# A change to a kernel

A Trainium2 kernel in raw Bass. Each change is traced through the code before it is run; then its result is given, and at the end why.

## The inputs

From the reference program:

~~~python
kernel_name = 'mk_xattn_ffn_d1_seqx_r8_d83af4'
~~~

The reference program's inputs, by name, type and shape:

~~~text
x: float32 [64, 64, 256]
ctx_2048: float32 [64, 64, 256]
mask_BxS2_ik0: int32 [64, 64]
L0_xattn_Wq: float32 [256, 256]
L0_xattn_bq: float32 [256]
L0_xattn_Wk: float32 [256, 256]
L0_xattn_bk: float32 [256]
L0_xattn_Wv: float32 [256, 256]
L0_xattn_bv: float32 [256]
L0_xattn_Wo: float32 [256, 256]
L0_xattn_bo: float32 [256]
L0_xattn_ln_gamma: float32 [256]
L0_xattn_ln_beta: float32 [256]
L0_xattn_residual_scale: float32 []
L0_ffn_norm_w: float32 [256]
L0_ffn_w_gv: float32 [2048, 256]
L0_ffn_w_out: float32 [256, 1024]
~~~

## The kernel

This version passes the check below. Parts that the changes do not touch are left out, as marked.

~~~python
from contextlib import ExitStack
import numpy as np
import concourse.bass as bass
from concourse import mybir
ALU = mybir.AluOpType
ACT = mybir.ActivationFunctionType
AX = mybir.AxisListType
F32 = mybir.dt.float32
BF16 = mybir.dt.bfloat16
F32R = mybir.dt.float32r
I32 = mybir.dt.int32
I16 = mybir.dt.int16
P = 128
BATCH, SEQ, D = 64, 64, 256
HEADS, HD = 16, 16
HIDDEN = 1024
TOKENS = BATCH * SEQ
GROUP = 512
GROUPS = TOKENS // GROUP
TILES = GROUP // P
KC = D // P
HC = HIDDEN // P
HPC = HEADS // KC
VS = HD + 1
EPS = 1e-5
QB = 127.0
SCORE_CLIP = 50.0
EXP_HIGH = float(np.exp(np.float64(SCORE_CLIP)))
EXP_LOW = float(np.exp(np.float64(-SCORE_CLIP)))
PROBS_EPS = 1e-8
ROUND = 1.5 * 2.0 ** 23
SCORE_BANK = (0, 1, 2)
WEIGH_BANK = (1, 2, 0, 1)
X_BANK, AV_BANK, Q_BANK, O_BANK, K_BANK, V_BANK = (2, 0), (2, 0), (1, 1), (2, 0), (2, 0), (1, 2)
def nth(step, per_step, i):
    return step * per_step + i + 1
def build_program(nc, x, ctxT, maskT, wqT, wkT, wvT, woT, bqc, bkc, bvc, bo, gamma, beta, rscale,
                  norm_w, wgvT, woutT, ident, out):
    stack = ExitStack()
    with stack:
        def sb(name, shape, dtype=F32):
            return stack.enter_context(nc.sbuf_tensor(name, shape, dtype))
        def sem(name):
            return stack.enter_context(nc.semaphore(name))
# ... lines 45 to 47 left out
        w_out8 = sb("w_out8", [P, HC, D], BF16)
        wraw = sb("wraw", [P, KC, 2 * HIDDEN])
        wraw2 = sb("wraw2", [P, HC, D])
        eye = sb("eye", [P, P])
        eye16 = sb("eye16", [P, P], BF16)
# ... lines 53 to 115 left out
        h_floor = sb("h_floor", [P, TILES])
        res_t = sb("res_t", [P, TILES, D])
        z8 = sb("z8", [P, TILES, D], I16)
        z8T = sb("z8T", [P, KC, GROUP], BF16)
        sg = sb("sg", [P, 2, GROUP])
        h_t = wraw[:, 0, :].rearrange("p (b a n) -> p b a n", b=2, a=2)
        hmax = sb("hmax", [P, 2])
        hm = sb("hm", [P, 2])
        hq = sb("hq", [P, 2])
        hd = sb("hd", [P, 2])
        h8 = sb("h8", [P, 2, HIDDEN], I16)
        h8T = sb("h8T", [P, HC, P], BF16)
        y_t = wraw2[:, TILES:2 * TILES, :]
        bank = [stack.enter_context(nc.psum_tensor(f"bank{i}", [P, GROUP], F32)) for i in range(3)]
        gv_ps = stack.enter_context(nc.psum_tensor("gv_ps", [P, 2, 2, GROUP], F32))
        ffn_ps = stack.enter_context(nc.psum_tensor("ffn_ps", [P, GROUP], F32))
        x_early = [[gv_ps[:, i, c, :] for c in range(KC)] for i in (0, 1)]
        q_early = [[gv_ps[:, i, c, :] for c in range(KC)] for i in (1, 0)]
        ffn16 = ffn_ps[:, :].bitcast(BF16)
        ffn_int = ffn_ps[:, :].bitcast(I16)
        loaded_proj, loaded_rest = sem("loaded_proj"), sem("loaded_rest")
        loaded_wffn = [sem(f"loaded_wffn{part}") for part in range(KC + 1)]
        x_loaded, ctx_loaded, xb_loaded = sem("x_loaded"), sem("ctx_loaded"), sem("xb_loaded")
        chain = sem("chain")
        wsum_ready, wtot_ready, wround_ready, wtern_ready = (sem(n) for n in ("wsum_ready", "wtot_ready", "wround_ready", "wtern_ready"))
        bvrep_ready, wobv_ready = sem("bvrep_ready"), sem("wobv_ready")
        pool_set, qbd_zeroed, vbd_set, eye16_ready = sem("pool_set"), sem("qbd_zeroed"), sem("vbd_set"), sem("eye16_ready")
# ... lines 143 to 157 left out
            sem(n) for n in ("stats3_done", "mv3_done", "sq3_done", "root3_done", "norm3_ready"))
        z_ready, zmax_ready, zscale_done, cg_ready, floor_done = (
            sem(n) for n in ("z_ready", "zmax_ready", "zscale_done", "cg_ready", "floor_done"))
        z8_ready, z8T_ready, z8T_copied = (sem(n) for n in ("z8_ready", "z8T_ready", "z8T_copied"))
        res_ready, gv_ready, silu_ready, h_ready = (sem(n) for n in ("res_ready", "gv_ready", "silu_ready", "h_ready"))
        hmax_ready, hscale_done, h8_ready = (sem(n) for n in ("hmax_ready", "hscale_done", "h8_ready"))
        h8T_ready, h8T_copied, y_ps_ready, y_ready = (sem(n) for n in ("h8T_ready", "h8T_copied", "y_ps_ready", "y_ready"))
        hd_ready, norm1_ready, res_scale_ready, bounds_ready, means_ready, table_ready = (
            sem(n) for n in ("hd_ready", "norm1_ready", "res_scale_ready", "bounds_ready", "means_ready", "table_ready"))
        stored = sem("stored")
        stood_dve, stood_pool = sem("stood_dve"), sem("stood_pool")
        x_v = x.rearrange("(g t p) d -> g p t d", t=TILES, p=P)
        out_v = out.rearrange("(g t p) d -> g p t d", t=TILES, p=P)
        ctx_v = ctxT.rearrange("(c p) (g n) -> p c g n", p=P, n=GROUP)
        N_PROJ, N_REST = 6, 8
        block = stack.enter_context(nc.Block())
        def steps(eng, first_step, step):
            first_step()
            for k in range(1, GROUPS - 2):
                step(k, True, True, True, True)
            step(GROUPS - 2, True, True, True, False)
            step(GROUPS - 1, True, True, False, False)
            step(GROUPS, False, True, False, False)
        def starts(k):
            return isinstance(k, int) and k == 0
        def low_part(queue, whole, parts, c, done):
            queue.tensor_tensor(parts[1][:, c, :], whole[:, c, :], parts[0][:, c, :].bitcast(F32), ALU.subtract).then_inc(done, 1)
        @block.sync
        def _(sp):
            def load_x(k):
                sp.dma_start(x_t[:, :, :], x_v[k]).then_inc(x_loaded, 16)
            def load_xb(k):
                sp.dma_start(xb[:, :, :], x_v[k]).then_inc(xb_loaded, 16)
            def load_ctx(k):
                for c in range(KC):
                    sp.dma_start(ctx_t[:, c, :], ctx_v[:, c, k, :]).then_inc(ctx_loaded, 16)
# ... lines 194 to 215 left out
            def spread_q(k, c):
                sp.wait_ge(q_copied, nth(k, KC, c))
                if c == 0 and starts(k):
                    sp.wait_ge(qbd_zeroed, 1)
                elif c == 0:
                    sp.wait_ge(scores_ready, nth(k - 1, 8, 7))
                for h in range(HPC):
                    sp.dma_start(q_bd[HD * h:HD * h + HD, c, h, :],
                                 qT[HD * h:HD * h + HD, c, :]).then_inc(q_spread[c], 16)
            def store(k, t):
                sp.wait_ge(y_ready, nth(k, TILES, t))
                sp.dma_start(out_v[k - 1][:, t, :], y_t[:, t, :]).then_inc(stored, 16)
            def step(k, attend, feed, ahead, far):
                if far:
                    sp.wait_ge(xh_ready, nth(k + 1, TILES, TILES - 1))
                    load_x(k + 2)
                if ahead:
                    sp.wait_ge(ctx_split, nth(k, KC, 1))
                    load_ctx(k + 1)
                if attend and not starts(k):
                    sp.wait_ge(x1_ready, nth(k - 1, TILES, TILES - 1))
                    load_xb(k)
                for t in range(TILES):
                    if ahead and t < KC:
                        spread_q(k + 1, t)
                    if feed:
                        store(k, t)
            for c in range(KC):
                spread_q(0, c)
            steps(sp, lambda: step(0, True, False, True, True), step)
            sp.wait_ge(stored, 16 * TILES * (GROUPS + 1))
        @block.gpsimd
        def _(pool):
            def stand():
                pool.sem_inc(stood_pool, 1)
# ... lines 251 to 269 left out
            def feed_scales(k):
                tt = nc.gpsimd.tensor_tensor
                pool.wait_ge(zscale_done, nth(k, 2, 0))
                tt(cg[:, :], zd[:, :], cs[:, :], ALU.mult).then_inc(cg_ready, 1)
                pool.wait_ge(cg_ready, nth(k, 1, 0))
                tt(cg_inv[:, :], cg[:, :], c_neg[:, :], ALU.pow).then_inc(floor_done, 1)
                tt(cgo[:, :], cg[:, :], c_out[:, :], ALU.mult).then_inc(floor_done, 1)
                pool.wait_ge(floor_done, nth(k, 3, 1))
                tt(h_floor[:, :], cg_inv[:, :], c_eps[:, :], ALU.mult).then_inc(floor_done, 1)
            def down_scale(k, t):
                c = slice(t % 2, t % 2 + 1)
                pool.wait_ge(hscale_done, nth(k, 2 * TILES, 2 * t))
                nc.gpsimd.tensor_tensor(hd[:, c], hm[:, c], cgo[:, t:t + 1], ALU.mult).then_inc(hd_ready, 1)
            def tops(k):
                if not starts(k):
                    pool.wait_ge(probs_ready, nth(k - 1, 3, 2))
                    pool.wait_ge(last_probs_ready, nth(k - 1, 2, 1))
                stand()
                nc.gpsimd.tensor_copy(top[:, :], top_all[:, bass.ds(k * TILES, TILES)]).then_inc(top_ready, 1)
# ... lines 289 to 295 left out
            def split_ctx(k):
                pool.wait_ge(ctx_high, nth(k, KC, 1))
                for c in range(KC):
                    low_part(nc.gpsimd, ctx_t, ctx_2, c, ctx_split)
# ... lines 300 to 303 left out
            def residual(k):
                pool.wait_ge(xb_loaded, 16 * (k + 1))
                stand()
                for t in range(TILES):
                    ins = nc.gpsimd.tensor_tensor(xb[:, t, :], xb[:, t, :], beta_b[:, :], ALU.add)
                ins.then_inc(xb_ready, 1)
# ... lines 310 to 342 left out
            def step(k, attend, feed, ahead, far):
                if attend:
                    tops(k)
                if feed:
                    feed_norm(k)
                    feed_scales(k)
                if attend:
                    clip_last(k)
                if ahead:
                    split_ctx(k + 1)
                if far:
                    ahead_norm(k + 2)
                if feed:
                    down_scale(k, 0)
                if ahead:
                    split_x(k + 1)
                if feed:
                    down_scale(k, 1)
                if attend:
                    residual(k)
                if feed:
                    down_scale(k, 2)
                    down_scale(k, 3)
                if attend:
                    out_norm(k)
# ... lines 368 to 375 left out
            steps(pool, first_step, step)
        @block.tensor
        def _(pe):
            for done, n in ((z8T_ready, 1), (gv_ready, 16), (h8T_ready, TILES), (y_ps_ready, TILES)):
                pe.sem_inc(done, n)
            def output_bias():
                pe.wait_ge(bvrep_ready, 1)
                for c in range(KC):
                    mm = nc.tensor.matmul(ffn_ps[:, 0:D], bv_rep[:, c, :], w_o[:, c, :], start=c == 0, stop=c == KC - 1)
                mm.then_inc(wobv_ready, 1)
            def weight_sums():
                pe.wait_ge(wsum_ready, KC + 1)
# ... lines 388 to 390 left out
            def x_turn(k, c, where=None):
                if where is None:
                    where = bank[X_BANK[c]]
                    pe.wait_ge(exp_done, nth(k - 1, 8, 5 + c))
                for t in range(TILES):
                    if c == 0:
                        pe.wait_ge(xh_ready, nth(k, TILES, t))
                    mm = nc.tensor.transpose(where[:, t * P:(t + 1) * P], xh[:, t, c * P:(c + 1) * P], eye[:, :])
                mm.then_inc(xT_ready, 1)
# ... lines 400 to 406 left out
            def project(c, w, src, where, done, split=None):
                three_passes(where[:, :], lambda a, i: w[a][:, i, c * P:(c + 1) * P], lambda b, i: src[b][:, i, :], split).then_inc(done, 1)
            def q_project(k, c, where=None):
                if starts(k):
                    pe.wait_ge(x_high, KC)
                else:
                    pe.wait_ge(x_split, nth(k, KC, 1))
                if where is None:
                    where = bank[Q_BANK[c]]
                    if c == 0:
                        pe.wait_ge(av_ready, nth(k - 1, TILES, 3))
                    else:
                        pe.wait_ge(q_copied, nth(k, KC, 0))
                project(c, w_q2, xhT_2, where, q_ready, x_split if starts(k) else None)
            def k_project(k, c):
                if c == 0:
                    pe.wait_ge(ctx_split, nth(k, KC, 1))
                if not starts(k):
                    pe.wait_ge(d_ready, nth(k - 1, TILES, 2 * c + 1))
                project(c, w_k2, ctx_2, bank[K_BANK[c]], k_ready)
            def v_project(k, half):
                if half == 1:
                    pe.wait_ge(k_copied, nth(k, KC, 0))
                else:
                    pe.wait_ge(q_copied, nth(k, KC, 1))
                    if not starts(k):
                        pe.wait_ge(av_ready, nth(k - 1, TILES, 3))
                for j in range(2):
                    t = 2 * half + j
                    mm = three_passes(bank[V_BANK[half]][:, j * D:(j + 1) * D],
                                      lambda a, i: ctx_2[a][:, i, t * P:(t + 1) * P], lambda b, i: w_v2[b][:, i, :])
                mm.then_inc(v_ready, 1)
            def scores(k, u):
                t, c = divmod(u, KC)
                if u == 0:
                    pe.wait_ge(k_copied, nth(k, KC, 1))
                if u < KC:
                    pe.wait_ge(q_spread[c], 16 * HPC * (k + 1))
                if u in (1, 2):
                    pe.wait_ge(v_copied, nth(k, 2, u - 1))
                if u >= 3:
                    pe.wait_ge(exp_done, nth(k, 8, u - 3))
                for e in range(2):
                    s = 2 * t + e
                    mm = nc.tensor.matmul(bank[SCORE_BANK[u % 3]][e * SEQ:(e + 1) * SEQ, :], kT[:, c, s * SEQ:(s + 1) * SEQ],
                                          q_bd[:, c, :, s * SEQ:(s + 1) * SEQ], start=True, stop=True)
                mm.then_inc(scores_ready, 1)
            def weigh(k, t, ahead):
                if t < 3:
                    pe.wait_ge(probs_ready, nth(k, 3, t))
                else:
                    pe.wait_ge(last_probs_ready, nth(k, 2, 1))
                if t == 0:
                    pe.wait_ge(exp_done, nth(k, 8, 7))
                elif t < 3 and ahead:
                    pe.wait_ge(xT_copied, nth(k + 1, KC, t - 1))
                elif t == 3:
                    pe.wait_ge(av_ready, nth(k, TILES, 0))
                if t == 0:
                    pe.wait_ge(v_copied, nth(k, 2, 1))
                where = bank[WEIGH_BANK[t]][:, 0:2 * HPC * VS].rearrange("p (e h j) -> p e h j", e=2, h=HPC)
                for h in range(HPC):
                    for c in range(KC):
                        for half in range(2):
                            row = c * SEQ + half * 32
                            mm = nc.tensor.matmul(where[row:row + 32, :, h, :],
                                                  probs[:, c * HPC + h, t, half * 32:half * 32 + 32],
                                                  v_bd[:, t, c * HPC + h, :], start=True, stop=True, tile_position=(0, row))
                mm.then_inc(weighed, 1)
            def av_turn(k, half):
                pe.wait_ge(av_ready, nth(k, TILES, 2 * half + 1))
                for j in range(2):
                    t = 2 * half + j
                    for e in range(2):
                        where = bank[AV_BANK[half]][:, j * D:(j + 1) * D].rearrange("p (c e s) -> p e c s", c=KC, e=2)
                        mm = nc.tensor.transpose(where[:, e], av[:, t, e * HPC:(e + 1) * HPC, :].rearrange("p h d -> p (h d)"), eye[:, :])
                mm.then_inc(avT_ready, 1)
            def o_project(k, half):
                pe.wait_ge(avT_copied, nth(k, 2, half))
                for j in range(2):
                    t = 2 * half + j
                    for c in range(KC):
                        mm = nc.tensor.matmul(bank[O_BANK[half]][:, j * D:(j + 1) * D], avT[:, t, c, :], w_o[:, c, :],
                                              start=c == 0, stop=c == KC - 1)
                mm.then_inc(o_ready, 1)
            def z_turn(k):
                if isinstance(k, int) and k == 1 or not isinstance(k, int):
                    pe.wait_ge(wtern_ready, 3)
                    pe.wait_ge(eye16_ready, 1)
                pe.wait_ge(y_ready, nth(k - 1, TILES, TILES - 1))
                pe.wait_ge(z8_ready, nth(k, TILES, TILES - 1))
                for c in range(KC):
                    for t in range(TILES):
                        mm = nc.tensor.transpose(ffn16[:, c * GROUP + t * P:c * GROUP + (t + 1) * P],
                                                 z8[:, t, c * P:(c + 1) * P].bitcast(BF16), eye16[:, :])
                mm.then_inc(z8T_ready, 1)
            def gate_value(k, t):
                for half in range(2):
                    if t == 0 and half == 0:
                        pe.wait_ge(z8T_copied, nth(k, 1, 0))
                    n = 2 * t + half - 2
                    pe.wait_ge(h_ready, nth(k, 8, n) if n >= 0 else nth(k - 1, 8, 8 + n))
                    for part in (1, 0):
                        at = part * HIDDEN + half * GROUP
                        for i in range(KC):
                            mm = nc.tensor.matmul(gv_ps[:, half, part, :], z8T[:, i, t * P:(t + 1) * P],
                                                  w_gv8[:, i, at:at + GROUP], start=i == 0, stop=i == KC - 1)
                        mm.then_inc(gv_ready, 1)
            def h_turn(k, t):
                pe.wait_ge(h8_ready, nth(k, TILES, t))
                if t > 0:
                    pe.wait_ge(y_ready, nth(k, TILES, t - 1))
                for i in range(HC):
                    mm = nc.tensor.transpose(ffn16[:, i * P:(i + 1) * P], h8[:, t % 2, i * P:(i + 1) * P].bitcast(BF16), eye16[:, :])
                mm.then_inc(h8T_ready, 1)
            def down(k, t):
                pe.wait_ge(h8T_copied, nth(k, TILES, t))
                for i in range(HC):
                    mm = nc.tensor.matmul(ffn_ps[:, 0:D], h8T[:, i, :], w_out8[:, i, :], start=i == 0, stop=i == HC - 1)
                mm.then_inc(y_ps_ready, 1)
            def step(k, attend, feed, ahead, far):
                if attend:
                    for u in range(8):
                        scores(k, u)
                if feed:
                    z_turn(k)
                if ahead:
                    x_turn(k + 1, 0)
                    x_turn(k + 1, 1)
                if feed:
                    gate_value(k, 0)
                if attend:
                    weigh(k, 0, ahead)
                    weigh(k, 1, ahead)
                    weigh(k, 2, ahead)
                if feed:
                    gate_value(k, 1)
                if attend:
                    weigh(k, 3, ahead)
                    av_turn(k, 0)
                if feed:
                    h_turn(k, 0)
                    gate_value(k, 2)
                    down(k, 0)
                if attend:
                    av_turn(k, 1)
                if ahead:
                    q_project(k + 1, 0)
                if feed:
                    h_turn(k, 1)
                    gate_value(k, 3)
                    down(k, 1)
                if ahead:
                    q_project(k + 1, 1)
                if attend:
                    o_project(k, 0)
                if feed:
                    h_turn(k, 2)
                if attend:
                    o_project(k, 1)
                if feed:
                    down(k, 2)
                if ahead:
                    k_project(k + 1, 0)
                    k_project(k + 1, 1)
                if feed:
                    h_turn(k, 3)
                if ahead:
                    v_project(k + 1, 0)
                if feed:
                    down(k, 3)
                if ahead:
                    v_project(k + 1, 1)
# ... lines 580 to 610 left out
        def _(act):
            act.sem_inc(silu_ready, 8)
            act.sem_inc(h8_ready, TILES)
            act.sem_inc(z8T_copied, 1)
            act.sem_inc(h8T_copied, TILES)
            act.sem_inc(res_ready, TILES)
            def load_table(func):
                nc.scalar.activation(warm[:, :], ones[:, 0:1], func).then_inc(table_ready, 1)
            def x_norm(k, tiles):
                if tiles[0] == 0:
                    act.wait_ge(norm1_ready, nth(k, 1, 0))
                    if not starts(k):
                        act.wait_ge(xT_ready, nth(k - 1, KC, 1))
                for t in tiles:
                    nc.scalar.activation(xh[:, t, :], x_t[:, t, :], ACT.Identity, scale=rstd1[:, t:t + 1],
                                         bias=neg_m_rstd1[:, t:t + 1]).then_inc(xh_ready, 1)
# ... lines 627 to 643 left out
            def q_evac(k, c, where=None):
                act.wait_ge(q_ready, nth(k, KC, c))
                if not starts(k):
                    act.wait_ge(q_spread[c], 16 * HPC * k)
                nc.scalar.activation(qT[:, c, :], (bank[Q_BANK[c]] if where is None else where)[:, :], ACT.Identity, bias=bq_c[:, c:c + 1]).then_inc(q_copied, 1)
            def k_evac(k, c):
                act.wait_ge(k_ready, nth(k, KC, c))
                if c == 0 and not starts(k):
                    act.wait_ge(scores_ready, nth(k - 1, 8, 7))
                nc.scalar.activation(kT[:, c, :], bank[K_BANK[c]][:, :], ACT.Identity, bias=bk_c[:, c:c + 1]).then_inc(k_copied, 1)
# ... lines 654 to 664 left out
            def exps(k, u):
                t, c = divmod(u, KC)
                act.wait_ge(scores_ready, nth(k, 8, u))
                if c == 0 and not starts(k):
                    act.wait_ge(weighed, nth(k - 1, TILES, t))
                nc.scalar.activation(probs[:, c * HPC:(c + 1) * HPC, t, :],
                                     bank[SCORE_BANK[u % 3]][:, :].rearrange("p (h s) -> p h s", s=SEQ),
                                     ACT.Exp, scale=HD ** -0.5).then_inc(exp_done, 1)
            def z_evac(k):
                act.wait_ge(z8T_ready, nth(k, 1, 0))
                act.wait_ge(gv_ready, nth(k - 1, 16, 15))
                nc.scalar.activation(z8T[:, :, :].rearrange("p c n -> p (c n)"), ffn_int, ACT.Copy).then_inc(z8T_copied, 1)
            def weight_ints(part):
                act.wait_ge(wround_ready, part + 1)
                raw, to = ((wraw2[:, :, :], w_out8[:, :, :]), (wraw[:, 0, :], w_gv8[:, 0, :]), (wraw[:, 1, :], w_gv8[:, 1, :]))[part]
                nc.scalar.activation(to, raw, ACT.Copy, bias=-ROUND).then_inc(wtern_ready, 1)
            def residual(k, t):
                if t == 0:
                    act.wait_ge(res_scale_ready, nth(k - 1, 3, 2))
                    act.wait_ge(y_ready, nth(k - 1, TILES, TILES - 1))
                nc.scalar.activation(res_t[:, t, :], x1[:, t, :], ACT.Identity, scale=one_r1[:, t:t + 1],
                                     bias=neg_m_r1[:, t:t + 1]).then_inc(res_ready, 1)
            def silu(k, t):
                for half in range(2):
                    n = 2 * t + half
                    act.wait_ge(gv_ready, nth(k, 16, 2 * n))
                    if n == 0:
                        act.wait_ge(cg_ready, nth(k, 1, 0))
                    act.wait_ge(h_ready, nth(k, 8, n - 2) if n >= 2 else nth(k - 1, 8, 6 + n))
                    nc.scalar.activation(sg[:, half, :], gv_ps[:, half, 1, :], ACT.Silu, scale=cg[:, t:t + 1]).then_inc(silu_ready, 1)
            def h_quant(k, t):
                act.wait_ge(hscale_done, nth(k, 2 * TILES, 2 * t + 1))
                act.wait_ge(h8T_ready, nth(k, TILES, t - 2) if t >= 2 else nth(k - 1, TILES, 2 + t))
                nc.scalar.activation(h8[:, t % 2, :], h_t[:, t % 2, :, :].rearrange("p a b -> p (a b)"), ACT.Copy,
                                     scale=hq[:, t % 2:t % 2 + 1]).then_inc(h8_ready, 1)
            def h_evac(k, t):
                act.wait_ge(h8T_ready, nth(k, TILES, t))
                nc.scalar.activation(h8T[:, :, :].rearrange("p c n -> p (c n)"), ffn_int, ACT.Copy).then_inc(h8T_copied, 1)
            def av_evac(k, half):
                act.wait_ge(avT_ready, nth(k, 2, half))
                if half == 0 and not starts(k):
                    act.wait_ge(o_ready, nth(k - 1, 2, 1))
                nc.scalar.activation(avT[:, 2 * half:2 * half + 2, :, :].rearrange("p t c n -> p (t c n)"),
                                     bank[AV_BANK[half]][:, :], ACT.Copy).then_inc(avT_copied, 1)
            def step(k, attend, feed, ahead, far):
                if attend:
                    for u in range(8):
                        exps(k, u)
                if feed:
                    z_evac(k)
                    load_table(ACT.Silu)
                    silu(k, 0)
                if ahead:
                    x_evac(k + 1, 0)
                    x_evac(k + 1, 1)
                    ctx_highs(k + 1)
                    x_highs(k + 1)
                if feed:
                    h_quant(k, 0)
                    silu(k, 1)
                    residual(k, 0)
                if attend:
                    av_evac(k, 0)
                if feed:
                    h_evac(k, 0)
                    h_quant(k, 1)
                    silu(k, 2)
                    residual(k, 1)
                if attend:
                    av_evac(k, 1)
                if feed:
                    h_evac(k, 1)
                if ahead:
                    q_evac(k + 1, 0)
                if feed:
                    h_quant(k, 2)
                    silu(k, 3)
                if ahead:
                    q_evac(k + 1, 1)
                if ahead and feed:
                    load_table(ACT.Exp)
                if feed:
                    h_evac(k, 2)
                if feed:
                    h_quant(k, 3)
                    residual(k, 2)
                    residual(k, 3)
                if ahead:
                    k_evac(k + 1, 0)
                if far:
                    x_norm(k + 2, (0, 1))
                if ahead:
                    k_evac(k + 1, 1)
                if feed:
                    h_evac(k, 3)
                if far:
                    x_norm(k + 2, (2, 3))
                if ahead:
                    v_evac(k + 1, 0)
                    v_evac(k + 1, 1)
# ... lines 765 to 799 left out
        def _(dve):
# ... lines 801 to 806 left out
            def stand():
                dve.sem_inc(stood_dve, 1)
# ... lines 809 to 813 left out
            def ahead_stats(k):
                dve.wait_ge(x_loaded, 16 * (k + 1))
                for t in range(TILES):
                    nc.vector.bn_stats(stat1[:, t, :], x_t[:, t, :]).then_inc(stats1_done, 1)
                aggregate(k, stat1, mv1, stats1_done, mv1_done)
# ... lines 819 to 834 left out
            def clip(k, pairs):
                dve.wait_ge(top_ready, nth(k, 1, 0))
                for t in pairs:
                    dve.wait_ge(exp_done, nth(k, 8, 2 * t + 1))
                    p = probs[:, :, t, :]
                    nc.vector.tensor_scalar(p, p, top[:, t:t + 1], EXP_LOW, ALU.min, ALU.max).then_inc(
                        probs_ready if t < 3 else last_probs_ready, 1 if t < 3 else KC)
            def normalise(k, t):
                w = bank[WEIGH_BANK[t]][:, 0:HPC * 2 * VS].rearrange("p (g j) -> p g j", j=VS)
                dve.wait_ge(weighed, nth(k, TILES, t))
                nc.vector.reciprocal(zr[:, t, :], w[:, :, HD]).then_inc(zr_ready, 1)
                dve.wait_ge(zr_ready, nth(k, TILES, t))
                if t == 0 and not starts(k):
                    dve.wait_ge(avT_ready, nth(k - 1, 2, 1))
                nc.vector.scalar_tensor_tensor(
                    out=av[:, t, :, :], in0=w[:, :, 0:HD], scalar=1.0 / (1.0 + PROBS_EPS),
                    in1=zr[:, t, :].unsqueeze(2).broadcast_to([P, 2 * HPC, HD]),
                    op0=ALU.mult, op1=ALU.mult).then_inc(av_ready, 1)
            def attend_out(k):
                for t in range(TILES):
                    dve.wait_ge(o_ready, nth(k, 2, t // 2))
                    nc.vector.tensor_tensor(d_t[:, t, :], bank[O_BANK[t // 2]][:, (t % 2) * D:(t % 2 + 1) * D],
                                            bo_b[:, :], ALU.add).then_inc(d_ready, 1)
            def attend_stats(k):
                for t in range(TILES):
                    dve.wait_ge(d_ready, nth(k, TILES, t))
                    nc.vector.bn_stats(stat2[:, t, :], d_t[:, t, :]).then_inc(stats2_done, 1)
            def attend_centre(k):
                aggregate(k, stat2, mv2, stats2_done, mv2_done)
                dve.wait_ge(mv2_done, nth(k, TILES, TILES - 1))
                for t in range(TILES):
                    nc.vector.scalar_tensor_tensor(out=dg[:, t, :], in0=d_t[:, t, :], scalar=mv2[:, t, 0:1],
                                                   in1=gamma_b[:, :], op0=ALU.subtract, op1=ALU.mult).then_inc(dg_ready, 1)
# ... lines 868 to 886 left out
            def feed_quant(k):
                if not (isinstance(k, int) and k > 1):
                    dve.wait_ge(wtern_ready, 3)
                dve.wait_ge(norm3_ready, nth(k, 1, 0))
                dve.wait_ge(zmax_ready, nth(k - 1, 1, 0))
                nc.vector.scalar_tensor_tensor(out=zd[:, :], in0=zmax[:, :], scalar=1.0 / QB, in1=z_floor[:, :],
                                               op0=ALU.mult, op1=ALU.max).then_inc(zscale_done, 1)
                dve.wait_ge(zscale_done, nth(k, 2, 0))
                nc.vector.reciprocal(zq[:, :], zd[:, :]).then_inc(zscale_done, 1)
                dve.wait_ge(zscale_done, nth(k, 2, 1))
                dve.wait_ge(z8T_ready, nth(k - 1, 1, 0))
                for t in range(TILES):
                    nc.vector.tensor_scalar(z8[:, t, :], z_t[:, t, :], zq[:, t:t + 1], None, ALU.mult).then_inc(z8_ready, 1)
            def hidden(k, t):
                b = t % 2
                for half in range(2):
                    n = 2 * t + half
                    dve.wait_ge(silu_ready, nth(k, 8, n))
                    dve.wait_ge(gv_ready, nth(k, 16, 2 * n + 1))
                    if half == 0:
                        dve.wait_ge(h8_ready, nth(k, TILES, t - 2) if t >= 2 else nth(k - 1, TILES, 2 + t))
                    nc.vector.tensor_tensor(h_t[:, b, half, :], gv_ps[:, half, 0, :], sg[:, half, :], ALU.mult).then_inc(h_ready, 1)
                dve.wait_ge(h_ready, nth(k, 8, 2 * t + 1))
                nc.vector.tensor_reduce(hmax[:, b:b + 1], h_t[:, b, :, :], AX.XY, ALU.max, apply_absolute_value=True).then_inc(hmax_ready, 1)
                dve.wait_ge(hmax_ready, nth(k, TILES, t))
                if t == 0:
                    dve.wait_ge(floor_done, nth(k, 3, 2))
                c = slice(b, b + 1)
                nc.vector.tensor_scalar(hm[:, c], hmax[:, c], h_floor[:, t:t + 1], 1.0 / QB, ALU.max, ALU.mult).then_inc(hscale_done, 1)
                dve.wait_ge(hscale_done, nth(k, 2 * TILES, 2 * t))
                nc.vector.reciprocal(hq[:, c], hm[:, c]).then_inc(hscale_done, 1)
            def feed_out(k, t):
                dve.wait_ge(y_ps_ready, nth(k, TILES, t))
                dve.wait_ge(hd_ready, nth(k, TILES, t))
                dve.wait_ge(res_ready, nth(k, TILES, t))
                if t == 0:
                    dve.wait_ge(stored, 16 * TILES * k)
                nc.vector.scalar_tensor_tensor(out=y_t[:, t, :], in0=ffn_ps[:, 0:D], scalar=hd[:, t % 2:t % 2 + 1],
                                               in1=res_t[:, t, :], op0=ALU.mult, op1=ALU.add).then_inc(y_ready, 1)
            def step(k, attend, feed, ahead, far):
                if feed:
                    feed_quant(k)
                if attend:
                    clip(k, range(3))
                if far:
                    ahead_stats(k + 2)
                if feed:
                    hidden(k, 0)
                if attend:
                    normalise(k, 0)
                    normalise(k, 1)
                    normalise(k, 2)
                if feed:
                    hidden(k, 1)
                if attend:
                    normalise(k, 3)
                if feed:
                    feed_out(k, 0)
                    hidden(k, 2)
                if feed:
                    feed_out(k, 1)
                    hidden(k, 3)
                if attend:
                    attend_out(k)
                    attend_stats(k)
                if feed:
                    feed_out(k, 2)
                if attend:
                    attend_centre(k)
                    attend_residual(k)
                    feed_scale(k)
                if feed:
                    feed_out(k, 3)
            for done, n in ((h_ready, 8), (hmax_ready, TILES), (hscale_done, 2 * TILES),
                            (zscale_done, 2), (z8_ready, TILES), (y_ready, TILES)):
                dve.sem_inc(done, n)
            ahead_stats(0)
            dve.wait_ge(loaded_proj, 16 * N_PROJ)
# ... lines 965 to 1013 left out
def kernel(x, ctx_2048, mask_BxS2_ik0, L0_xattn_Wq, L0_xattn_bq, L0_xattn_Wk, L0_xattn_bk, L0_xattn_Wv,
# ... lines 1015 to 1018 left out
    def arr(a):
        return np.ascontiguousarray(np.asarray(a))
    def chunks(v):
        return arr(np.asarray(v).reshape(KC, P).T)
# ... lines 1023 to 1036 left out
    args = [nc.dram_tensor(n, a.shape, mybir.dt.from_np(a.dtype), kind="ExternalInput").ap() for n, a in arrays.items()]
    out = nc.dram_tensor("y_out", (TOKENS, D), F32, kind="ExternalOutput").ap()
# ... lines 1039 to 1042 left out
~~~

## The check

Each version is built for the chip and then run in the instruction-level simulator with its race detector on. The run must end, and the outputs must be finite and agree with the reference within bounds. A version can fail by a data race, a semaphore race, a deadlock, NaN or inf, wrong values, a read of memory that it has not written, or a refusal by the build. The simulator fills memory that was never written with NaN and refuses most reads of bytes that still belong to an earlier tile.

## Change 1, to the kernel above

~~~diff
--- before.py
+++ after.py
@@ -116,23 +116,23 @@
         h_floor = sb("h_floor", [P, TILES])
         res_t = sb("res_t", [P, TILES, D])
         z8 = sb("z8", [P, TILES, D], I16)
-        z8T = sb("z8T", [P, KC, GROUP], BF16)
+        z8Ti = sb("z8Ti", [P, TILES * KC, P], I16)
+        z8T = sb("z8T", [P, TILES * KC, P], BF16)
         sg = sb("sg", [P, 2, GROUP])
         h_t = wraw[:, 0, :].rearrange("p (b a n) -> p b a n", b=2, a=2)
         hmax = sb("hmax", [P, 2])
-        hm = sb("hm", [P, 2])
-        hq = sb("hq", [P, 2])
-        hd = sb("hd", [P, 2])
-        h8 = sb("h8", [P, 2, HIDDEN], I16)
-        h8T = sb("h8T", [P, HC, P], BF16)
+        hm = sb("hm", [P, TILES])
+        hq = sb("hq", [P, TILES])
+        hd = sb("hd", [P, TILES])
+        h8 = wraw[:, 1, 0:HIDDEN].bitcast(I16).rearrange("p (b n) -> p b n", b=2)
+        h8Ti = wraw[:, 1, HIDDEN:2 * HIDDEN].bitcast(I16).rearrange("p (b i n) -> p b i n", b=2, i=HC)
+        h8T = sb("h8T", [P, 2, HC, P], BF16)
         y_t = wraw2[:, TILES:2 * TILES, :]
         bank = [stack.enter_context(nc.psum_tensor(f"bank{i}", [P, GROUP], F32)) for i in range(3)]
         gv_ps = stack.enter_context(nc.psum_tensor("gv_ps", [P, 2, 2, GROUP], F32))
         ffn_ps = stack.enter_context(nc.psum_tensor("ffn_ps", [P, GROUP], F32))
         x_early = [[gv_ps[:, i, c, :] for c in range(KC)] for i in (0, 1)]
         q_early = [[gv_ps[:, i, c, :] for c in range(KC)] for i in (1, 0)]
-        ffn16 = ffn_ps[:, :].bitcast(BF16)
-        ffn_int = ffn_ps[:, :].bitcast(I16)
         loaded_proj, loaded_rest = sem("loaded_proj"), sem("loaded_rest")
         loaded_wffn = [sem(f"loaded_wffn{part}") for part in range(KC + 1)]
         x_loaded, ctx_loaded, xb_loaded = sem("x_loaded"), sem("ctx_loaded"), sem("xb_loaded")
@@ -158,14 +158,15 @@
             sem(n) for n in ("stats3_done", "mv3_done", "sq3_done", "root3_done", "norm3_ready"))
         z_ready, zmax_ready, zscale_done, cg_ready, floor_done = (
             sem(n) for n in ("z_ready", "zmax_ready", "zscale_done", "cg_ready", "floor_done"))
-        z8_ready, z8T_ready, z8T_copied = (sem(n) for n in ("z8_ready", "z8T_ready", "z8T_copied"))
+        z8_ready, z8T_landed, z8T_copied = (sem(n) for n in ("z8_ready", "z8T_landed", "z8T_copied"))
         res_ready, gv_ready, silu_ready, h_ready = (sem(n) for n in ("res_ready", "gv_ready", "silu_ready", "h_ready"))
         hmax_ready, hscale_done, h8_ready = (sem(n) for n in ("hmax_ready", "hscale_done", "h8_ready"))
-        h8T_ready, h8T_copied, y_ps_ready, y_ready = (sem(n) for n in ("h8T_ready", "h8T_copied", "y_ps_ready", "y_ready"))
+        h8T_landed = [sem(f"h8T_landed{b}") for b in range(2)]
+        h8T_copied, y_ps_ready, y_ready = (sem(n) for n in ("h8T_copied", "y_ps_ready", "y_ready"))
         hd_ready, norm1_ready, res_scale_ready, bounds_ready, means_ready, table_ready = (
             sem(n) for n in ("hd_ready", "norm1_ready", "res_scale_ready", "bounds_ready", "means_ready", "table_ready"))
         stored = sem("stored")
-        stood_dve, stood_pool = sem("stood_dve"), sem("stood_pool")
+        stood_dve, stood_pool, stood_sp = sem("stood_dve"), sem("stood_pool"), sem("stood_sp")
         x_v = x.rearrange("(g t p) d -> g p t d", t=TILES, p=P)
         out_v = out.rearrange("(g t p) d -> g p t d", t=TILES, p=P)
         ctx_v = ctxT.rearrange("(c p) (g n) -> p c g n", p=P, n=GROUP)
@@ -225,7 +226,21 @@
             def store(k, t):
                 sp.wait_ge(y_ready, nth(k, TILES, t))
                 sp.dma_start(out_v[k - 1][:, t, :], y_t[:, t, :]).then_inc(stored, 16)
+            def turn_z(k):
+                sp.wait_ge(z8_ready, nth(k, TILES, TILES - 1))
+                sp.sem_inc(stood_sp, 1)
+                sp.wait_ge(z8T_copied, nth(k - 1, 1, 0))
+                sp.sem_inc(stood_sp, 1)
+                sp.dma_start_transpose(z8Ti[:, :, :], z8[:, :, :].rearrange("p t d -> p (t d)")).then_inc(z8T_landed, 16)
+            def turn_h(k, t):
+                sp.wait_ge(h8_ready, nth(k, TILES, t))
+                sp.sem_inc(stood_sp, 1)
+                sp.wait_ge(h8T_copied, nth(k, TILES, t - 2) if t >= 2 else nth(k - 1, TILES, 2 + t))
+                sp.sem_inc(stood_sp, 1)
+                sp.dma_start_transpose(h8Ti[:, t % 2, :, :], h8[:, t % 2, :]).then_inc(h8T_landed[t % 2], 16)
             def step(k, attend, feed, ahead, far):
+                if feed:
+                    turn_z(k)
                 if far:
                     sp.wait_ge(xh_ready, nth(k + 1, TILES, TILES - 1))
                     load_x(k + 2)
@@ -235,11 +250,21 @@
                 if attend and not starts(k):
                     sp.wait_ge(x1_ready, nth(k - 1, TILES, TILES - 1))
                     load_xb(k)
-                for t in range(TILES):
-                    if ahead and t < KC:
-                        spread_q(k + 1, t)
-                    if feed:
-                        store(k, t)
+                if feed:
+                    turn_h(k, 0)
+                    turn_h(k, 1)
+                    store(k, 0)
+                    turn_h(k, 2)
+                if ahead:
+                    spread_q(k + 1, 0)
+                if feed:
+                    store(k, 1)
+                    turn_h(k, 3)
+                if ahead:
+                    spread_q(k + 1, 1)
+                if feed:
+                    store(k, 2)
+                    store(k, 3)
             for c in range(KC):
                 spread_q(0, c)
             steps(sp, lambda: step(0, True, False, True, True), step)
@@ -277,7 +302,7 @@
                 pool.wait_ge(floor_done, nth(k, 3, 1))
                 tt(h_floor[:, :], cg_inv[:, :], c_eps[:, :], ALU.mult).then_inc(floor_done, 1)
             def down_scale(k, t):
-                c = slice(t % 2, t % 2 + 1)
+                c = slice(t, t + 1)
                 pool.wait_ge(hscale_done, nth(k, 2 * TILES, 2 * t))
                 nc.gpsimd.tensor_tensor(hd[:, c], hm[:, c], cgo[:, t:t + 1], ALU.mult).then_inc(hd_ready, 1)
             def tops(k):
@@ -376,7 +401,7 @@
             steps(pool, first_step, step)
         @block.tensor
         def _(pe):
-            for done, n in ((z8T_ready, 1), (gv_ready, 16), (h8T_ready, TILES), (y_ps_ready, TILES)):
+            for done, n in ((gv_ready, 16), (y_ps_ready, TILES)):
                 pe.sem_inc(done, n)
             def output_bias():
                 pe.wait_ge(bvrep_ready, 1)
@@ -489,47 +514,30 @@
                         mm = nc.tensor.matmul(bank[O_BANK[half]][:, j * D:(j + 1) * D], avT[:, t, c, :], w_o[:, c, :],
                                               start=c == 0, stop=c == KC - 1)
                 mm.then_inc(o_ready, 1)
-            def z_turn(k):
-                if isinstance(k, int) and k == 1 or not isinstance(k, int):
-                    pe.wait_ge(wtern_ready, 3)
-                    pe.wait_ge(eye16_ready, 1)
-                pe.wait_ge(y_ready, nth(k - 1, TILES, TILES - 1))
-                pe.wait_ge(z8_ready, nth(k, TILES, TILES - 1))
-                for c in range(KC):
-                    for t in range(TILES):
-                        mm = nc.tensor.transpose(ffn16[:, c * GROUP + t * P:c * GROUP + (t + 1) * P],
-                                                 z8[:, t, c * P:(c + 1) * P].bitcast(BF16), eye16[:, :])
-                mm.then_inc(z8T_ready, 1)
             def gate_value(k, t):
                 for half in range(2):
                     if t == 0 and half == 0:
+                        if isinstance(k, int) and k == 1 or not isinstance(k, int):
+                            pe.wait_ge(wtern_ready, 3)
                         pe.wait_ge(z8T_copied, nth(k, 1, 0))
                     n = 2 * t + half - 2
                     pe.wait_ge(h_ready, nth(k, 8, n) if n >= 0 else nth(k - 1, 8, 8 + n))
                     for part in (1, 0):
                         at = part * HIDDEN + half * GROUP
                         for i in range(KC):
-                            mm = nc.tensor.matmul(gv_ps[:, half, part, :], z8T[:, i, t * P:(t + 1) * P],
+                            mm = nc.tensor.matmul(gv_ps[:, half, part, :], z8T[:, t * KC + i, :],
                                                   w_gv8[:, i, at:at + GROUP], start=i == 0, stop=i == KC - 1)
                         mm.then_inc(gv_ready, 1)
-            def h_turn(k, t):
-                pe.wait_ge(h8_ready, nth(k, TILES, t))
-                if t > 0:
-                    pe.wait_ge(y_ready, nth(k, TILES, t - 1))
-                for i in range(HC):
-                    mm = nc.tensor.transpose(ffn16[:, i * P:(i + 1) * P], h8[:, t % 2, i * P:(i + 1) * P].bitcast(BF16), eye16[:, :])
-                mm.then_inc(h8T_ready, 1)
             def down(k, t):
                 pe.wait_ge(h8T_copied, nth(k, TILES, t))
+                pe.wait_ge(y_ready, nth(k, TILES, t - 1) if t else nth(k - 1, TILES, TILES - 1))
                 for i in range(HC):
-                    mm = nc.tensor.matmul(ffn_ps[:, 0:D], h8T[:, i, :], w_out8[:, i, :], start=i == 0, stop=i == HC - 1)
+                    mm = nc.tensor.matmul(ffn_ps[:, 0:D], h8T[:, t % 2, i, :], w_out8[:, i, :], start=i == 0, stop=i == HC - 1)
                 mm.then_inc(y_ps_ready, 1)
             def step(k, attend, feed, ahead, far):
                 if attend:
                     for u in range(8):
                         scores(k, u)
-                if feed:
-                    z_turn(k)
                 if ahead:
                     x_turn(k + 1, 0)
                     x_turn(k + 1, 1)
@@ -545,7 +553,6 @@
                     weigh(k, 3, ahead)
                     av_turn(k, 0)
                 if feed:
-                    h_turn(k, 0)
                     gate_value(k, 2)
                     down(k, 0)
                 if attend:
@@ -553,15 +560,12 @@
                 if ahead:
                     q_project(k + 1, 0)
                 if feed:
-                    h_turn(k, 1)
                     gate_value(k, 3)
                     down(k, 1)
                 if ahead:
                     q_project(k + 1, 1)
                 if attend:
                     o_project(k, 0)
-                if feed:
-                    h_turn(k, 2)
                 if attend:
                     o_project(k, 1)
                 if feed:
@@ -569,8 +573,6 @@
                 if ahead:
                     k_project(k + 1, 0)
                     k_project(k + 1, 1)
-                if feed:
-                    h_turn(k, 3)
                 if ahead:
                     v_project(k + 1, 0)
                 if feed:
@@ -611,8 +613,6 @@
         def _(act):
             act.sem_inc(silu_ready, 8)
             act.sem_inc(h8_ready, TILES)
-            act.sem_inc(z8T_copied, 1)
-            act.sem_inc(h8T_copied, TILES)
             act.sem_inc(res_ready, TILES)
             def load_table(func):
                 nc.scalar.activation(warm[:, :], ones[:, 0:1], func).then_inc(table_ready, 1)
@@ -670,10 +670,6 @@
                 nc.scalar.activation(probs[:, c * HPC:(c + 1) * HPC, t, :],
                                      bank[SCORE_BANK[u % 3]][:, :].rearrange("p (h s) -> p h s", s=SEQ),
                                      ACT.Exp, scale=HD ** -0.5).then_inc(exp_done, 1)
-            def z_evac(k):
-                act.wait_ge(z8T_ready, nth(k, 1, 0))
-                act.wait_ge(gv_ready, nth(k - 1, 16, 15))
-                nc.scalar.activation(z8T[:, :, :].rearrange("p c n -> p (c n)"), ffn_int, ACT.Copy).then_inc(z8T_copied, 1)
             def weight_ints(part):
                 act.wait_ge(wround_ready, part + 1)
                 raw, to = ((wraw2[:, :, :], w_out8[:, :, :]), (wraw[:, 0, :], w_gv8[:, 0, :]), (wraw[:, 1, :], w_gv8[:, 1, :]))[part]
@@ -694,12 +690,12 @@
                     nc.scalar.activation(sg[:, half, :], gv_ps[:, half, 1, :], ACT.Silu, scale=cg[:, t:t + 1]).then_inc(silu_ready, 1)
             def h_quant(k, t):
                 act.wait_ge(hscale_done, nth(k, 2 * TILES, 2 * t + 1))
-                act.wait_ge(h8T_ready, nth(k, TILES, t - 2) if t >= 2 else nth(k - 1, TILES, 2 + t))
+                if t >= 2:
+                    act.wait_ge(h8T_copied, nth(k, TILES, t - 2))
+                else:
+                    act.wait_ge(h8T_copied, nth(k - 1, TILES, 2 + t))
                 nc.scalar.activation(h8[:, t % 2, :], h_t[:, t % 2, :, :].rearrange("p a b -> p (a b)"), ACT.Copy,
-                                     scale=hq[:, t % 2:t % 2 + 1]).then_inc(h8_ready, 1)
-            def h_evac(k, t):
-                act.wait_ge(h8T_ready, nth(k, TILES, t))
-                nc.scalar.activation(h8T[:, :, :].rearrange("p c n -> p (c n)"), ffn_int, ACT.Copy).then_inc(h8T_copied, 1)
+                                     scale=hq[:, t:t + 1]).then_inc(h8_ready, 1)
             def av_evac(k, half):
                 act.wait_ge(avT_ready, nth(k, 2, half))
                 if half == 0 and not starts(k):
@@ -711,7 +707,6 @@
                     for u in range(8):
                         exps(k, u)
                 if feed:
-                    z_evac(k)
                     load_table(ACT.Silu)
                     silu(k, 0)
                 if ahead:
@@ -725,15 +720,11 @@
                     residual(k, 0)
                 if attend:
                     av_evac(k, 0)
-                if feed:
-                    h_evac(k, 0)
                     h_quant(k, 1)
                     silu(k, 2)
                     residual(k, 1)
                 if attend:
                     av_evac(k, 1)
-                if feed:
-                    h_evac(k, 1)
                 if ahead:
                     q_evac(k + 1, 0)
                 if feed:
@@ -744,8 +735,6 @@
                 if ahead and feed:
                     load_table(ACT.Exp)
                 if feed:
-                    h_evac(k, 2)
-                if feed:
                     h_quant(k, 3)
                     residual(k, 2)
                     residual(k, 3)
@@ -755,8 +744,6 @@
                     x_norm(k + 2, (0, 1))
                 if ahead:
                     k_evac(k + 1, 1)
-                if feed:
-                    h_evac(k, 3)
                 if far:
                     x_norm(k + 2, (2, 3))
                 if ahead:
@@ -894,9 +881,17 @@
                 dve.wait_ge(zscale_done, nth(k, 2, 0))
                 nc.vector.reciprocal(zq[:, :], zd[:, :]).then_inc(zscale_done, 1)
                 dve.wait_ge(zscale_done, nth(k, 2, 1))
-                dve.wait_ge(z8T_ready, nth(k - 1, 1, 0))
                 for t in range(TILES):
                     nc.vector.tensor_scalar(z8[:, t, :], z_t[:, t, :], zq[:, t:t + 1], None, ALU.mult).then_inc(z8_ready, 1)
+            def z_copy(k):
+                dve.wait_ge(z8T_landed, 16 * k)
+                if not (isinstance(k, int) and k == 1):
+                    dve.wait_ge(gv_ready, nth(k - 1, 16, 15))
+                nc.vector.tensor_copy(z8T[:, :, :], z8Ti[:, :, :]).then_inc(z8T_copied, 1)
+            def h_copy(k, t):
+                dve.wait_ge(h8T_landed[t % 2], 32 * (k - 1) + 16 * (t // 2 + 1))
+                dve.wait_ge(y_ps_ready, nth(k, TILES, t - 2) if t >= 2 else nth(k - 1, TILES, 2 + t))
+                nc.vector.tensor_copy(h8T[:, t % 2, :, :], h8Ti[:, t % 2, :, :]).then_inc(h8T_copied, 1)
             def hidden(k, t):
                 b = t % 2
                 for half in range(2):
@@ -911,8 +906,8 @@
                 dve.wait_ge(hmax_ready, nth(k, TILES, t))
                 if t == 0:
                     dve.wait_ge(floor_done, nth(k, 3, 2))
-                c = slice(b, b + 1)
-                nc.vector.tensor_scalar(hm[:, c], hmax[:, c], h_floor[:, t:t + 1], 1.0 / QB, ALU.max, ALU.mult).then_inc(hscale_done, 1)
+                c = slice(t, t + 1)
+                nc.vector.tensor_scalar(hm[:, c], hmax[:, b:b + 1], h_floor[:, t:t + 1], 1.0 / QB, ALU.max, ALU.mult).then_inc(hscale_done, 1)
                 dve.wait_ge(hscale_done, nth(k, 2 * TILES, 2 * t))
                 nc.vector.reciprocal(hq[:, c], hm[:, c]).then_inc(hscale_done, 1)
             def feed_out(k, t):
@@ -921,13 +916,15 @@
                 dve.wait_ge(res_ready, nth(k, TILES, t))
                 if t == 0:
                     dve.wait_ge(stored, 16 * TILES * k)
-                nc.vector.scalar_tensor_tensor(out=y_t[:, t, :], in0=ffn_ps[:, 0:D], scalar=hd[:, t % 2:t % 2 + 1],
+                nc.vector.scalar_tensor_tensor(out=y_t[:, t, :], in0=ffn_ps[:, 0:D], scalar=hd[:, t:t + 1],
                                                in1=res_t[:, t, :], op0=ALU.mult, op1=ALU.add).then_inc(y_ready, 1)
             def step(k, attend, feed, ahead, far):
                 if feed:
                     feed_quant(k)
                 if attend:
                     clip(k, range(3))
+                if feed:
+                    z_copy(k)
                 if far:
                     ahead_stats(k + 2)
                 if feed:
@@ -938,18 +935,21 @@
                     normalise(k, 2)
                 if feed:
                     hidden(k, 1)
+                    h_copy(k, 0)
                 if attend:
                     normalise(k, 3)
                 if feed:
+                    hidden(k, 2)
+                    h_copy(k, 1)
                     feed_out(k, 0)
-                    hidden(k, 2)
-                if feed:
+                    hidden(k, 3)
+                    h_copy(k, 2)
                     feed_out(k, 1)
-                    hidden(k, 3)
                 if attend:
                     attend_out(k)
                     attend_stats(k)
                 if feed:
+                    h_copy(k, 3)
                     feed_out(k, 2)
                 if attend:
                     attend_centre(k)
@@ -958,7 +958,7 @@
                 if feed:
                     feed_out(k, 3)
             for done, n in ((h_ready, 8), (hmax_ready, TILES), (hscale_done, 2 * TILES),
-                            (zscale_done, 2), (z8_ready, TILES), (y_ready, TILES)):
+                            (zscale_done, 2), (z8_ready, TILES), (z8T_copied, 1), (h8T_copied, TILES), (y_ready, TILES)):
                 dve.sem_inc(done, n)
             ahead_stats(0)
             dve.wait_ge(loaded_proj, 16 * N_PROJ)
~~~

### Trace

1. The diff in order:
 - Buffers: adds `z8Ti`. `z8T` becomes [P, 8, P]. `hm/hq/hd` widen to 4 columns. `h8` and `h8Ti` become I16 views of `wraw[:, 1, :]`. `h8T` gets two slots. The `ffn16/ffn_int` views go.
 - Semaphores: `z8T_ready` and `h8T_ready` give way to `z8T_landed`, `h8T_landed[2]`; `stood_sp` is new.
 - SP: adds `turn_z` and `turn_h`, and reorders `store` and `spread_q`.
 - Pool: `down_scale` uses column t.
 - PE: loses `z_turn` and `h_turn`; `gate_value` and `down` get waits and new indices.
 - ACT: loses `z_evac`, `h_evac` and two initial increments; `h_quant` waits on `h8T_copied`; step lines are removed.
 - DVE: adds `z_copy` and `h_copy`, column t in `hidden`, a new order and new initial increments.

2. Views. `wraw[:, 1, 0:1024]` is 4096 bytes per partition, so 2048 I16, split b=2 into 1024 each. `h8Ti` takes the other half: 2048 I16 as (2, 8, 128). The halves are disjoint. `h_t` is in `wraw[:, 0]`. SBUF net growth: `z8Ti` +2 KiB, the second `h8T` slot +2 KiB, `h8` -4 KiB, columns +24 bytes. That is small.

3. Does `h8` overwrite raw weights still to be read? `weight_ints(2)` reads `wraw[:, 1, :]` and then increments `wtern_ready`. `feed_quant(1)` waits `wtern_ready` 3 on DVE. `hidden(1,0)` follows and raises `hscale_done`, on which `h_quant(1,0)` waits. For calls in feed order the raw reads are complete first.

4. Transposes. `z8` is I16, [128, 1024], and `z8Ti[:, t*KC+i, :]` receives 128-column block t*2+i, which matches `z8T[:, t * KC + i, :]` in `gate_value`. `h8` gives 8 blocks, matching `HC`. The Trainium skill asks for HWDGE issue, a 2-byte dtype, an SBUF destination and a partition count that is a multiple of 16; SP, I16 and 128 satisfy these. All transposes are issued from SP, so there is one transposing stream. DVE converts I16 to BF16 in SBUF.

5. Landing counts. `z8T_landed` reaches 16 for k=1 and 128 for k=8; `z_copy` waits `16 * k`. For `h8T_landed[0]`, k=1 has t=0 at 16 and t=2 at 32; at k=8, 240 and 256. These equal `32*(k-1)+16*(t//2+1)`. Could two DMAs share one count in flight? `turn_h(k,t)` waits `h8T_copied` of t-2, raised only after DVE waited for the earlier landing. That closes it.

6. Overwrites. `h_copy(k,t)` waits `y_ps_ready` for t-2 before rewriting an `h8T` slot. `down(k,t)` waits `y_ready` of the previous tile before rewriting `ffn_ps`. `z_copy` waits `gv_ready(k-1,15)`; k=1 has no earlier reader in feed. `z8` may be rewritten without a `z8T_ready` wait, since DVE itself ran `z_copy(k-1)` after waiting for `z8T_landed`.

7. Initial increments. `z8T_copied` 1 and `h8T_copied` 4 move to DVE's start: `turn_z(1)` waits nth(0,1,0)=1, and `turn_h(1,0)` waits nth(0,4,2)=3. Both are met.

8. Columns. `hidden` writes `hm[:, t]`, `hq[:, t]`; `down_scale` reads `hm[:, t]` and writes `hd[:, t]`; `feed_out` reads `hd[:, t]`. Each agrees.

9. DVE order in a middle trip: `hidden 1`, `h_copy 0`, `normalise 3`, `hidden 2`, `h_copy 1`, `feed_out 0`. `hidden(k,2)` needs `silu(k,2)`, which follows `av_evac(k,0)`; that needs `normalise(k,3)`, already issued. `feed_out(k,0)` needs `down(k,0)`, which needs `h_copy(k,0)`, already issued. SP's `turn_h(k,2)` follows `store(k,0)`, released by `feed_out(k,0)` before `h_copy(k,2)`. A middle trip closes without a cycle.

10. ACT's step after the removals reads:
 `if attend:` / `av_evac(k, 0)` / `h_quant(k, 1)` / `silu(k, 2)` / `residual(k, 1)`.
 The removed pair was `if feed:` and `h_evac(k, 0)`. With that header gone, the three feed calls belong to `attend`. Is there a trip where the two flags differ? `steps` calls `step(GROUPS, False, True, False, False)` with GROUPS = 4096/512 = 8, so yes: k=8 has attend False and feed True. There ACT skips `h_quant(8,1)`, `silu(8,2)` and `residual(8,1)`.

11. Counts for k=8. `silu_ready` starts at 8, and steps 1 to 7 add 8 each: 64. In step 8 `silu(8,0)` and `silu(8,1)` bring it to 68. ACT then goes to `h_quant(8,2)`, which waits `hscale_done` nth(8,8,5)=70. Those increments come from `hidden(8,2)`, which waits `silu_ready` nth(8,8,4)=69. The only later source is `silu(8,3)`, behind `h_quant(8,2)` on ACT's in-order stream. DVE waits at 69 against 68, and ACT at 70 against 68.

12. SP confirms it: `turn_h(8,1)` waits `h8_ready` nth(8,4,1)=34, while 4+28+1=33 is reached. SP stops too, and its last wait on `stored` never completes.

13. Can step 0 supply the missing increments? ACT's first step is left out. If it is its own body, as the `x_early`/`q_early` arguments and `weight_ints` suggest, nothing is added. If it called `step(0, True, False, ...)`, then `h_quant(0,1)` would pass its waits (`hscale_done` 8 ≥ 4, `h8T_copied` ≥ 0), read `h_t` and `hq` before feed wrote them, and raise `h8_ready` to 5. Then `turn_h(1,0)` would pass its wait at 5 before `h8[:, 0]` is written: a race. Either way the count is broken.

14. Other places: `gate_value` takes over the `wtern_ready` wait from `z_turn`; the `eye16_ready` wait leaves with the last printed use of `eye16`. These cause no failure.

15. Weighing: the transpose path and slot reuse are ordered. The lost `if feed:` on ACT breaks the last group. With a separate first step, ACT, DVE and SP wait for ever in step 8 on every schedule, so a hang is forecast. A race from step 0 is the lesser alternative.

Verdict before the run: it deadlocks (chance of passing: 3 in 100).

### Result

The version deadlocked.

~~~text
DeadlockException: Deadlock detected!
simulate(): machine quiescent with 23 timeline(s) still parked — deadlock:
  Core 0: DVE waits for ACT, ACT waits for DVE.
  Core 0: DVE is stuck at I-6146 (EventSemaphore, just before kernel.py:903): silu_ready (Sem174) is 68 a
~~~

## Trying a fix

Steps 10 and 11 found this fault. The message, cut after "68 a", has DVE parked on `silu_ready` at 68, below the 69 that `hidden(8, 2)` needs; `silu(8, 2)` is skipped under `attend`. The repair restores `if feed:` before `h_quant(k, 1)`; the other printed step functions keep their headers.

~~~diff
--- before.py
+++ after.py
@@ -721,4 +721,5 @@
                 if attend:
                     av_evac(k, 0)
+                if feed:
                     h_quant(k, 1)
                     silu(k, 2)
~~~

In step 8 ACT now issues `h_quant(8, 1)`, `silu(8, 2)` and `residual(8, 1)`, so `silu_ready` can reach 72 and `h8_ready` 36. Steps 1 to 7 keep their order, and DVE issues `feed_out(8, 0)` before `h_copy(8, 2)`, so SP can go on to `turn_h(8, 2)`. No buffer grows. The risk is a race or a wrong value in the transposed path that shows only late in the last group or in the final comparison. Chance of passing: 88 in 100.

The patched version passed the check.

The run confirms that the last group now drains and that the outputs agree with the reference; the patched version was not run on a chip. The patch cures the fault and adds no wait. It gives up no part of change 1: the transposes issued from SP, the copies on DVE and the views into `wraw` all stay. The printed step functions show no second place to mend: those of PE and DVE lost some `if feed:` headers as well, so not every header was kept, but each call left there still stands under its own flag.

## Why change 1 failed

The rule comes from the code: each call has to sit under the flag of its own work, since `steps` ends with `step(GROUPS, False, True, False, False)`, where attend and feed differ. Before the change, the `if feed:` above `h_evac(k, 0)` covered the three calls below it as well.

The same waits could not be met on a chip either: the Trainium skill's page "Debugging Trainium Hangs" lists unsatisfiable semaphore waits as a cause of hangs.

The trace in hindsight. The forecast of a hang was right. Steps 10 and 11 decided it, and their counts hold.

Step 9 is false in one detail: it says that `av_evac(k,0)` "needs `normalise(k,3)`". `av_turn(k, 0)` waits for `av_ready` at nth(k, TILES, 1), which `normalise(k, 1)` supplies. That call stands earlier still on DVE, so the conclusion of no cycle in a middle trip is unchanged.

Step 13 left open what ACT's left-out first step does. The printed 68 settles it: had step 0 run `silu(0, 2)`, two more increments would have made the count 70. Steps 3 to 8 on the transposes and slot reuse are not contradicted; the patched version keeps those lines and passes.

To carry over. When a removed call takes an `if` header with it, check which condition now governs the calls left below, and run the trips in which the two flags differ, here the last one with attend False and feed True.
